# A change to a kernel

A Trainium2 kernel in raw Bass. Each change is traced through the code before it is run; then its result is given, and at the end why.

## The inputs

From the reference program:

~~~python
kernel_name = 'mk_gnn_ffn_d1_gnn_r8_eb9bb8'
~~~

The reference program's inputs, by name, type and shape:

~~~text
x: float32 [6250, 256]
src: int32 [100000]
dst: int32 [100000]
edge_weight: float32 [100000]
L0_gnn_Wq1: float32 [256, 256]
L0_gnn_bq1: float32 [256]
L0_gnn_Wk1: float32 [256, 256]
L0_gnn_bk1: float32 [256]
L0_gnn_Wv1: float32 [256, 256]
L0_gnn_bv1: float32 [256]
L0_gnn_We1: float32 [1, 256]
L0_gnn_Wskip1: float32 [256, 256]
L0_gnn_bskip1: float32 [256]
L0_gnn_Wbeta1: float32 [768, 1]
L0_gnn_Wq2: float32 [256, 256]
L0_gnn_bq2: float32 [256]
L0_gnn_Wk2: float32 [256, 256]
L0_gnn_bk2: float32 [256]
L0_gnn_Wv2: float32 [256, 256]
L0_gnn_bv2: float32 [256]
L0_gnn_We2: float32 [1, 256]
L0_gnn_Wskip2: float32 [256, 256]
L0_gnn_bskip2: float32 [256]
L0_gnn_Wbeta2: float32 [768, 1]
L0_ffn_gate_w: float32 [256, 8]
L0_ffn_gate_b: float32 [8]
L0_ffn_w1: float32 [8, 256, 1024]
L0_ffn_b1: float32 [8, 1024]
L0_ffn_w2: float32 [8, 1024, 256]
L0_ffn_b2: float32 [8, 256]
~~~

## The kernel

This version passes the check below. Parts that the changes do not touch are left out, as marked.

~~~python
from contextlib import ExitStack
import numpy as np
import concourse.bass as bass
from concourse import mybir
F32 = mybir.dt.float32
I32 = mybir.dt.int32
ALU = mybir.AluOpType
ACT = mybir.ActivationFunctionType
AX = mybir.AxisListType.X
ds = bass.ds
P = 128
NODES, EDGES, D, HEADS = 6250, 100000, 256, 8
HD = D // HEADS
LAYERS = 3
J = 4
SE = P * J
SUPER = -(-EDGES // SE)
# ... lines 18 to 27 stand in the diff
QX = 2 * D + HEADS
BIG = 1e30
HUGE = 1e38
SCALE = float(HD) ** -0.5
FAR = 1 << 20
START = 1
EXPERTS, FF = 8, 1024
CAP = max(1, -(-5 * NODES // (4 * EXPERTS)))
# ... lines 36 to 42 stand in the diff
    def at(self, iteration):
        assert self.n in (0, self.per), (self.n, self.per)
        self.base, self.n = iteration * self.per + self.start, 0
    def inc(self, ins):
        self.n += 1
        ins.then_inc(self.sem, 1)
    def wait(self):
        self.eng.wait_ge(self.sem, self.base + self.n)
    def link(self, ins):
        self.inc(ins)
        self.wait()
KB = 13
KACT = 4
SEMAPHORES = ""
def build(nc, a, out):
    dram = lambda name, shape, dt=F32: nc.dram_tensor(name, shape, dt, kind="Internal").ap()
# ... lines 59 to 66 stand in the diff
    y_dram = dram("y_dram", (EXPERTS * 2 * HALF, D))
    with ExitStack() as ctx:
        def sb(name, shape, dt=F32):
            return ctx.enter_context(nc.sbuf_tensor("s_" + name, shape, dt))
# ... lines 71 to 74 left out
        psQ = pb("psQ", [P, 4, 512])
        psG = pb("psG", [P, 512])
# ... lines 77 to 83 stand in the diff
        iota_c = sb("iota_c", [P, 1])
        ident = sb("ident", [P, P])
        tri = sb("tri", [P, P])
        ones = sb("ones", [P, P])
        selA = sb("selA", [PB, HEADS])
# ... lines 89 to 119 stand in the diff
        lhs2 = sb("lhs2", [HEADS, U, HEADS])
        ccol = sb("ccol", [PB, 1])
        gd = sb("gd", [PB, 1])
# ... lines 123 to 134 stand in the diff
        rden = sb("rden", [P, 2, HEADS])
# ... lines 136 to 140 left out
        mv = sb("mv", [P, 2, 2])
# ... lines 142 to 148 stand in the diff
            n = int(np.prod(shape))
            assert at + n <= room, (at, n)
            names = " ".join(f"d{i}" for i in range(len(shape)))
            flat = of[:, at:at + n]
            if dt is not None:
                flat = flat.bitcast(dt)
            if len(shape) == 1:
                return flat, at + n
            return flat.rearrange(f"p ({names}) -> p {names}",
                                  **{f"d{i}": x for i, x in enumerate(shape)}), at + n
# ... lines 159 to 164 left out
        dloc, o = view(o, 2, SE)
        res2, o = view(o, 2, SE + 1)
# ... lines 167 to 187 stand in the diff
        qxb, o = view(o, 2, QX)
# ... lines 189 to 202 left out
        kv_in = [[sem(f"kv_in_{r}_{i}") for i in range(U)] for r in range(2)]
        q_in = [sem(f"q_in_{i}") for i in range(U)]
# ... lines 205 to 208 left out
        pst = [sem(f"proj_stored_{i}") for i in range(2)]
# ... lines 210 to 234 stand in the diff
        NGATE = NBLK * EXPERTS
# ... lines 236 to 243 left out
        run, o = view(o, NBLK, EXPERTS, of=accT, room=ACCN)
# ... lines 245 to 248 left out
        base, o = view(o, NBLK, of=accT, room=ACCN)
# ... lines 250 to 263 left out
        xsc, _ = view(o, EU, D)
        yb, _ = view(o1, CT, D)
# ... lines 266 to 537 left out
        def _(sp):
            sp.dma_start(lastI[0:KH, :], a["last"].to_broadcast([KH, SUPER - 1])).then_inc(s["last_in"], 16)
            sp.wait_ge(s["steps_ready"], 1)
            for g in range(2):
                for h in range(HEADS):
                    sp.dma_start(res_dram[g * KH * HEADS + h:(g + 1) * KH * HEADS:HEADS, :],
                                 res2[0:KH, g, :]).then_inc(s["setup_st"], 16)
                for i in range(3):
                    sp.dma_start(meta_dram[i:i + 1, g * KH:(g + 1) * KH].rearrange("a k -> k a"),
# ... lines 547 to 553 stand in the diff
            sp.wait_ge(s["setup_st"], 2 * (HEADS + 3) * 16 + 16)
# ... lines 555 to 563 left out
            with sp.Fori(0, LAYERS) as l:
# ... lines 565 to 569 left out
                sp.dma_start(we_bc[:, :], a["we"][ds(l, 1), :].to_broadcast([P, D])).then_inc(s["w_in"], 16)
# ... lines 571 to 573 left out
                with sp.Fori(0, PAIRS) as m:
                    for r in range(2):
                        sp.wait_ge(s["tr_done"], l * NBLK + m * 2 + r + 1)
                        sp.dma_start(hb[:, r, :], h_dram[ds((m * 2 + r) * P, P), :]).then_inc(hb_in[r], 16)
# ... lines 578 to 595 stand in the diff
                with sp.Fori(0, LOOPS) as m:
                    for r in range(EU):
                        sp.wait_ge(s["hout_ready"], l * PAIRS + m * EU + r + 1)
                        sp.dma_start(xr[:, r, :, :], qx_dram[ds((m * EU + r) * 2 * P, 2 * P), 0:D]
                                     .rearrange("(n p) d -> p n d", n=2)).then_inc(xr_in[r], 16)
# ... lines 601 to 611 stand in the diff
            pool.iota(part_i[:, 1:3], [[KH, 2]], base=0, channel_multiplier=1).then_inc(s["iotas"], 1)
            pool.iota(sel_i[0:PB, 0:HEADS], [[-1, HEADS]], base=0, channel_multiplier=1).then_inc(s["iotas"], 1)
            pool.iota(sel_i[0:PB, HEADS:HEADS + U], [[-HEADS, U]], base=0, channel_multiplier=1
                      ).then_inc(s["iotas"], 1)
            pool.iota(sel_i[0:HEADS, HEADS + U:], [[0, U], [1, HEADS]], base=0, channel_multiplier=-1
                      ).then_inc(s["iotas"], 1)
            pool.memset(ones[:, :], 1.0).then_inc(s["iotas"], 1)
            pool.memset(Us[:, :], 0.0).then_inc(s["iotas"], 1)
            pool.memset(G[:, :, :, :, :].rearrange("p r i j n -> p (r i j n)"), 0.0).then_inc(s["zeros"], 1)
            pool.wait_ge(s["zeros"], 1)
            ZW = 2 * U * J * P
            flat_slots = slots_dram.rearrange("(p r) d -> p (r d)", p=P)
            for i in range(ZERO_DMAS):
                pool.dma_start(flat_slots[:, i * ZW:(i + 1) * ZW], G[:, :, :, :, :].rearrange(
                    "p r i j n -> p (r i j n)")).then_inc(s["zero_st"], 16)
            pool.wait_ge(s["t_ready"], 1)
            for g in range(2):
                for name, dst in (("dst", rawI), ("src", srcR), ("ew", ewF)):
                    pool.indirect_dma_start(dst[0:KH, g, :], None, a[name],
                                            bass.IndirectOffsetOnAxis(ap=tI[0:KH, g:g + 1], axis=0)
# ... lines 632 to 637 left out
            with pool.Fori(0, LAYERS) as l:
# ... lines 639 to 643 left out
                pool.memset(accT[:, :], 0.0).then_inc(s["acc_zero"], 1)
                with pool.Fori(0, PAIRS) as m:
                    for r in range(2):
                        pool.wait_ge(s["pout"], l * NBLK + m * 2 + r + 1)
                        pool.dma_start(kv_dram[ds((m * 2 + r) * P, P), :], kvb[:, r, :]).then_inc(pst[r], 16)
                        pool.dma_start(qx_dram[ds((m * 2 + r) * P, P), :], qxb[:, r, :]).then_inc(pst[r], 16)
# ... lines 650 to 670 stand in the diff
                        pool.wait_ge(s["hout_ready"], l * PAIRS + m * EU + r + 1 + EU)
# ... lines 672 to 675 left out
        def _(act):
# ... lines 677 to 681 left out
            act.wait_ge(s["zero_st"], ZERO_DMAS * 16)
            with act.Fori(0, LAYERS) as l:
                with act.Fori(0, PAIRS) as m:
                    for r in range(2):
                        gi = l * NBLK + m * 2 + r
                        act.wait_ge(s["tr_done"], gi + 1 + 2)
# ... lines 688 to 734 stand in the diff
                        act.wait_ge(s["z_ready"], l * PAIRS + m * EU + r + 1)
                        act.activation(ez[:, :], zc[:, :], ACT.Exp, scale=-1.0).then_inc(s["z_exp"], 1)
            moe_act(act)
        @block.tensor
        def _(pe):
            pe.wait_ge(s["steps_ready"], 1)
            for g in range(2):
                for i, arr in enumerate((srcF, dloc, ewF)):
                    bank = (psQ[:, 0, :], psQ[:, 1, :], psQ[:, 2, :], psQ[:, 3, :], psG[:, :], psA[:, :])[3 * g + i]
                    for j in range(J):
                        last = pe.transpose(bank[:, j * P:j * P + KH], arr[0:KH, g, j:SE:J], ident[0:KH, 0:KH])
                    last.then_inc(s["setup_t"], 1)
            pe.wait_ge(s["setup_done"], 1)
            with pe.Fori(0, LAYERS) as l:
                pe.wait_ge(s["w_in"], (l + 1) * (7 * 16))
                held(pe)
                with pe.Fori(0, PAIRS) as m:
                    for r in range(2):
# ... lines 753 to 755 left out
                        for c in range(2):
                            last = pe.transpose(psG[:, c * P:(c + 1) * P], hb[:, r, c * P:(c + 1) * P], ident[:, :])
                        last.then_inc(s["tr_done"], 1)
                        pe.wait_ge(s["hT_done"], gi + 1 + START)
                        pe.wait_ge(s["ev_done"], gi + 1)
                        for half in range(2):
                            for c in range(2):
                                last = pe.matmul(psQ[:, 2 * r + half, :], hT[:, r, c, :],
# ... lines 764 to 833 stand in the diff
        def _(dve):
            setup = Chain(dve, s["setup_chain"])
# ... lines 836 to 887 left out
            r_first, r_last, r_blk, cont, whole, t0, t1, t2, t3, crs = [x[0:HEADS, :] for x in row]
# ... lines 889 to 896 stand in the diff
            dve.tensor_scalar(dn8[:, :], cont, 1.0, BIG, ALU.subtract, ALU.mult)
            dve.tensor_scalar(dd8[:, :], whole, 1.0, BIG, ALU.subtract, ALU.mult)
# ... lines 899 to 930 left out
            with dve.Fori(0, LAYERS) as l:
# ... lines 932 to 936 left out
                def project(m, first):
                    for r in range(2):
# ... lines 939 to 944 left out
                        dve.tensor_tensor(qxb[:, r, 0:2 * D], psQ[:, 2 * r + 1, :], bias_bc[:, 2 * D:],
                                          ALU.add).then_inc(s["ev_done"], 1)
                        dve.wait_ge(s["ev_done"], gi + 1 + 2)
                        pc.link(dve.tensor_tensor(qprod, qxb[:, r, D:2 * D], we_bc[:, :], ALU.mult))
                        dve.tensor_reduce(qxb[:, r, 2 * D:QX], qprod.rearrange("p (h d) -> p h d", h=HEADS),
                                          AX, ALU.add).then_inc(s["pout"], 1)
# ... lines 951 to 971 stand in the diff
                    cb.at(bn.g)
                    dve.wait_ge(s["res_in"], (bn.g + 1) * 16)
                    dve.wait_ge(s["at_done"], bn.g + 1)
                    cb.link(dve.tensor_tensor_scan(F1[:, :], res[:, 0:SE], psT[0:PB, :], -BIG, ALU.add, ALU.max))
# ... lines 976 to 984 stand in the diff
                def maxima_3(bn):
                    dve.wait_ge(s["max_down"], bn.g + 1)
                    cb.link(dve.tensor_copy(ccol[:, :], psB[0:PB, 32:33]))
                    cb.link(dve.tensor_tensor_scan(F2[:, :], res[:, 0:SE], psT[0:PB, :], ccol[:, 0:1],
                                                   ALU.add, ALU.max))
                    cb.inc(dve.tensor_tensor_scan(M[:, ::-1], res[:, SE:0:-1], F2[:, ::-1], -BIG,
                                                  ALU.add, ALU.max))
                    cb.wait()
                    dve.sem_inc(s["scanned"], 1)
                    cb.inc(dve.tensor_tensor(Dm[:, :], psT[0:PB, :], M[:, :], ALU.subtract))
                    cb.inc(dve.tensor_tensor(gd[:, :], ccol[:, :], M[:, 0:1], ALU.subtract))
                def maxima_4(bn):
                    cb.inc(dve.tensor_scalar(crossOH[:, :], iota_r[0:PB, :], crossc[:, ds(bn.B, 1)], None,
                                             ALU.is_equal))
# ... lines 999 to 1048 stand in the diff
                ep = Chain(dve, s["ep_chain"], 12)
                with dve.Fori(0, LOOPS) as m:
                    for r in range(EU):
                        it = l * PAIRS + m * EU + r
# ... lines 1053 to 1059 stand in the diff
                        ep.inc(dve.tensor_tensor(tew[:, :, :], two[:, :, :, HD + 1], rden[:, :, :], ALU.mult))
                        ep.link(dve.tensor_tensor(split(ov), two[:, :, :, 0:HD], bc(rden[:, :, :]), ALU.mult))
# ... lines 1062 to 1114 left out
~~~

## The check

Each version is built for the chip and then run in the instruction-level simulator with its race detector on. The run must end, and the outputs must be finite and agree with the reference within bounds. A version can fail by a data race, a semaphore race, a deadlock, NaN or inf, wrong values, a read of memory that it has not written, or a refusal by the build. The simulator fills memory that was never written with NaN and refuses most reads of bytes that still belong to an earlier tile.

## Change 1, to the kernel above

~~~diff
--- before.py
+++ after.py
@@ -18,10 +18,13 @@
 NBLK = 50
 REAL_BLK = -(-NODES // P)
 NPAD = NBLK * P
-U = 4
+U = 5
 STEPS = -(-(SUPER + REAL_BLK - 1) // U) * U
 NB = STEPS // U
-KH = STEPS // 2
+RS = 2 * U
+LAG = 7
+KH = -(-STEPS // 2)
+SLOTS = 2 * KH
 PB = U * HEADS
 AW = HD + 2
 QW = D + HEADS
@@ -36,7 +39,7 @@
 CAPP = 1024
 CT = CAPP // P
 HALF = 489
-assert NB % 2 == 1 and NBLK % 10 == 0 and 2 * HALF >= CAP and STEPS % 2 == 0
+assert NB % 2 == 1 and NBLK % 10 == 0 and 2 * HALF >= CAP
 class Chain:
     def __init__(self, eng, sem, per=None, start=0):
         self.eng, self.sem, self.per, self.start, self.base, self.n = eng, sem, per, start, start, 0
@@ -59,8 +62,8 @@
     h_dram = dram("h_dram", (NPAD, D))
     kv_dram = dram("kv_dram", (NPAD, 2 * D))
     qx_dram = dram("qx_dram", (NPAD, QX))
-    res_dram = dram("res_dram", (STEPS * HEADS, SE + 1))
-    meta_dram = dram("meta_dram", (4, STEPS))
+    res_dram = dram("res_dram", (SLOTS * HEADS, SE + 1))
+    meta_dram = dram("meta_dram", (4, SLOTS))
     x2_dram = dram("x2_dram", (NPAD, D))
     xn_dram = dram("xn_dram", (NPAD, D))
     slots_dram = dram("slots_dram", (EXPERTS * CAPP, D))
@@ -77,7 +80,6 @@
         psA = pb("psA", [P, 512])
         psT = pb("psT", [P, 512])
         psB = pb("psB", [P, 512])
-        iota_i = sb("iota_i", [P, SUPER], I32)
         part_i = sb("part_i", [P, 4], I32)
         sel_i = sb("sel_i", [P, HEADS + U + U * HEADS], I32)
         iota_r = sb("iota_r", [P, P])
@@ -89,31 +91,29 @@
         selB = sb("selB", [PB, U])
         selD = sb("selD", [HEADS, U, HEADS])
         e8 = sb("e8", [P, EXPERTS])
-        srcI = sb("srcI", [P, STEPS, J], I32)
-        ndl = sb("ndl", [P, STEPS, J])
-        ewT = sb("ewT", [P, STEPS, J])
-        dn8 = sb("dn8", [HEADS, STEPS])
-        dd8 = sb("dd8", [HEADS, STEPS])
-        blkI = sb("blkI", [1, STEPS], I32)
+        srcI = sb("srcI", [P, SLOTS, J], I32)
+        ndl = sb("ndl", [P, SLOTS, J])
+        ewT = sb("ewT", [P, SLOTS, J])
+        dn8 = sb("dn8", [HEADS, SLOTS])
+        dd8 = sb("dd8", [HEADS, SLOTS])
+        blkI = sb("blkI", [1, SLOTS], I32)
         crossc = sb("crossc", [PB, NB])
         accT = sb("acc", [P, NBLK * HEADS * AW])
         acc = accT[:, :].rearrange("p (b h w) -> p b h w", b=NBLK, h=HEADS)
+        accF = accT[:, :].rearrange("p (b w) -> p b w", b=NBLK)
         RING = 2 * U * J * 2 * D
         ringT = sb("ring", [P, RING])
         kv = ringT[:, :].rearrange("p (r s j w) -> p r s j w", r=2, s=U, j=J)
         G = sb("G", [P, 2, U, J, P])
         OH = sb("OH", [P, 2, J, P])
         qring = sb("qring", [P, U, QW])
-        prod = sb("prod", [P, 2, J, D])
-        al1 = sb("al1", [P, 2, J, HEADS])
-        al2 = sb("al2", [P, 2, J, HEADS])
+        prod = sb("prod", [P, J, HEADS, HD + 1])
         alpha = sb("alpha", [P, 2, J, U, HEADS])
         res = sb("res", [PB, SE + 1])
         F1 = sb("F1", [PB, SE])
         F2 = sb("F2", [PB, SE])
         M = sb("M", [PB, SE])
-        Dm = sb("Dm", [PB, SE])
-        pT = sb("pT", [PB, SE])
+        Dm, pT = F1, F2
         LB = sb("LB", [PB, U])
         Us = sb("Us", [HEADS, U + 1])
         cc = sb("cc", [HEADS, U])
@@ -123,12 +123,11 @@
         gx = sb("gx", [PB, 1])
         gm = sb("gm", [PB, PB])
         crossOH = sb("crossOH", [PB, P])
-        pB = sb("pB", [P, J, U, HEADS])
-        fB = sb("fB", [P, U, HEADS])
+        pB = sb("pB", [P, 2, J, U, HEADS])
+        fB = sb("fB", [P, 2, U, HEADS])
         W = sb("W", [P, 2, J, HEADS, AW])
         idxb = sb("idxb", [P, 2, U, J], I32)
         we_bc = sb("we_bc", [P, D])
-        wb_bc = sb("wb_bc", [P, 3, D])
         wA = sb("wA", [P, D])
         wB = sb("wB", [P, D])
         den = sb("den", [P, 2, HEADS])
@@ -142,7 +141,6 @@
         ve = sb("ve", [P, 2])
         sd = sb("sd", [P, 2])
         rstd = sb("rstd", [P, 2])
-        lastI = sb("lastI", [P, SUPER - 1], I32)
         tI = sb("tI", [P, 2], I32)
         small3 = sb("small3", [P, 2, 3])
         def view(at, *shape, of=ringT, room=RING, dt=None):
@@ -167,21 +165,24 @@
         posA, o = view(o, SUPER - 1)
         cmpT, o = view(o, SUPER - 1)
         kcol, o = view(o, 2)
+        iota_i, o = view(o, SUPER, dt=I32)
+        lastI, o = view(o, SUPER - 1, dt=I32)
         tcol, o = view(o, 2)
         nbc, o = view(o, 2)
         o += o % 2
         row = [None] * 10
         for i in range(10):
-            row[i], _ = view(i * STEPS, STEPS, of=accT, room=NBLK * HEADS * AW)
+            row[i], _ = view(i * SLOTS, SLOTS, of=accT, room=NBLK * HEADS * AW)
         EU = 5
         ACCN = NBLK * HEADS * AW
-        o = 10 * STEPS
+        o = 10 * SLOTS
         lx, o = view(o, EU, 2, D, of=accT, room=ACCN)
         ly, o = view(o, EU, 2, D, of=accT, room=ACCN)
         lh, o = view(o, EU, 2, D, of=accT, room=ACCN)
         o = 0
         wcat, o = view(o, 2, 4 * D)
         bias_bc, o = view(o, 4 * D)
+        wb_bc, o = view(o, 3, D)
         hb, o = view(o, 2, D)
         hT, o = view(o, 2, 2, P)
         kvb, o = view(o, 2, 2 * D)
@@ -210,25 +211,36 @@
         PAIRS = NBLK // 2
         LOOPS = PAIRS // EU
         class Batch:
-            def __init__(self, l, B, par, half):
-                self.B, self.par = B, par
-                self.g = l * NB + B
-                self.use = l * ((NB + 1) // 2 if par == 0 else NB // 2) + half
-            def k(self, i):
-                return self.B * U + i
-            def n(self, i):
-                return self.g * U + i
+            def __init__(self, l, m, c):
+                self.B, self.r = m * 2 + c, c % 2
+                self.g = l * NB + self.B
+                self.use = l * ((NB + 1 - self.r) // 2) + (m + c // 2)
+        class Step:
+            def __init__(self, batch, i):
+                self.batch, self.i, self.r, self.use = batch, i, batch.r, batch.use
+                self.k, self.n = batch.B * U + i, batch.g * U + i
         def edge_loop(eng, l, body):
-            body(Batch(l, 0, 0, 0), None)
-            with eng.Fori(0, NB // 2) as m:
-                body(Batch(l, m * 2 + 1, 1, m), Batch(l, m * 2, 0, m))
-                body(Batch(l, m * 2 + 2, 0, m + 1), Batch(l, m * 2 + 1, 1, m))
-            body(None, Batch(l, NB - 1, 0, NB // 2))
+            def run(m, c, inside=False):
+                def batch(d):
+                    return Batch(l, m, c + d) if inside or 0 <= c + d < NB else None
+                def step(d):
+                    b = batch(d // U)
+                    return None if b is None else Step(b, d % U)
+                body(step, batch)
+            loops = (NB - 3) // 2
+            for c in range(-1, 2):
+                run(0, c)
+            with eng.Fori(0, loops) as m:
+                for c in range(2, 4):
+                    run(m, c, True)
+            for c in range(2 + 2 * loops, NB + 2):
+                run(0, c)
         def rounds(eng, n, body):
             body(0, True)
             with eng.Fori(1, n) as m:
                 body(m, False)
         ZERO_DMAS = EXPERTS * CAPP * D // (P * 2 * U * J * P)
+        split = lambda x: x.rearrange("p n (h d) -> p n h d", h=HEADS)
         flat3 = lambda x: x.rearrange("p b e -> p (b e)")
         def held(eng):
             eng.sem_inc(s["held"], 1)
@@ -547,7 +559,7 @@
                                  small3[0:KH, g, i:i + 1], allow_slow_non_contiguous=True).then_inc(s["setup_st"], 16)
             sp.wait_ge(s["setup_st"], 2 * (HEADS + 3) * 16)
             for i in range(3):
-                sp.dma_start(row[i][0:HEADS, :], meta_dram[i:i + 1, :].to_broadcast([HEADS, STEPS])
+                sp.dma_start(row[i][0:HEADS, :], meta_dram[i:i + 1, :].to_broadcast([HEADS, SLOTS])
                              ).then_inc(s["rows_in"], 16)
             sp.wait_ge(s["rows_ready"], 1)
             sp.dma_start(meta_dram[3:4, :], row[9][0:1, :]).then_inc(s["setup_st"], 16)
@@ -578,18 +590,17 @@
                 for r in range(2):
                     sp.wait_ge(pst[r], (l + 1) * (PAIRS * 32))
                 held(sp)
-                def body(an, bn):
+                def body(step, batch):
+                    an = batch(0)
                     if an is None:
                         return
-                    blocks = []
-                    for i in range(U):
-                        blocks.append(sp.value_load(blkI[0:1, ds(an.k(i), 1)], min_val=0,
-                                                    max_val=NBLK - 1))
-                    for i, b in enumerate(blocks):
-                        sp.wait_ge(s["q_ready"], (an.n(i) + 1) * 2)
-                        sp.dma_start(qring[:, i, :], qx_dram[ds(b * P, P), 2 * D - D:QX]).then_inc(q_in[i], 16)
+                    steps = [step(i) for i in range(U)]
+                    blocks = [sp.value_load(blkI[0:1, ds(x.k, 1)], min_val=0, max_val=NBLK - 1) for x in steps]
+                    for x, b in zip(steps, blocks):
+                        sp.wait_ge(s["q_ready"], (x.n + 1) * 2)
+                        sp.dma_start(qring[:, x.i, :], qx_dram[ds(b * P, P), D:QX]).then_inc(q_in[x.i], 16)
                     sp.wait_ge(s["scanned"], an.g + START)
-                    sp.dma_start(res[:, :], res_dram[ds(an.k(0) * HEADS, PB), :]).then_inc(s["res_in"], 16)
+                    sp.dma_start(res[:, :], res_dram[ds(steps[0].k * HEADS, PB), :]).then_inc(s["res_in"], 16)
                 edge_loop(sp, l, body)
                 sp.wait_ge(s["acc_done"], (l + 1) * STEPS + START)
                 held(sp)
@@ -601,11 +612,13 @@
             moe_sync(sp)
         @block.gpsimd
         def _(pool):
-            for name, n in (("q_ready", 2 * U), ("agg_done", 2 * U), ("v_used", 2 * U), ("qb_free", 2), ("tr_done", 2),
+            for name, n in (("q_ready", 2 * U), ("agg_done", RS), ("v_used", RS), ("k_used", 2), ("et_done", 2),
+                            ("w_dve", RS), ("w_act", RS), ("scaled", RS), ("tr_done", 2),
                             ("mm_done", 2), ("ev_done", 2), ("hout_ready", EU), ("ln_done", EU), ("y_mm", 2 * CT),
                             ("y_ev", 2), ("fo_done", EU)):
                 pool.sem_inc(s[name], n)
-            for name in ("scanned", "hT_done", "pb_done", "w_dve", "acc_done", "oh_done", "chain_B", "act_B", "h_cp"):
+            for name in ("scanned", "hT_done", "pb_done", "alpha_ready", "acc_done", "oh_done", "chain_B", "act_B",
+                         "h_cp"):
                 pool.sem_inc(s[name], START)
             pool.iota(iota_i[:, :], [[1, SUPER]], base=0, channel_multiplier=0).then_inc(s["iotas"], 1)
             pool.iota(part_i[:, 0:1], [[1, 1]], base=0, channel_multiplier=1).then_inc(s["iotas"], 1)
@@ -650,21 +663,23 @@
                 for r in range(2):
                     pool.wait_ge(pst[r], (l + 1) * (PAIRS * 32))
                 held(pool)
-                def body(an, bn):
+                def body(step, batch):
+                    an = batch(0)
                     if an is None:
                         return
                     for i in range(U):
-                        pool.wait_ge(s["v_used"], an.n(i) + 1)
-                        held(pool)
-                        pool.tensor_copy(idxb[:, an.par, i, :], srcI[:, ds(an.k(i), 1), :].rearrange(
-                            "p k j -> p (k j)")).then_inc(s["idx_done"], 1)
-                        pool.wait_ge(s["idx_done"], an.n(i) + 1)
+                        x = step(i)
+                        pool.wait_ge(s["v_used"], x.n + 1)
+                        if i == 0:
+                            held(pool)
+                            pool.tensor_copy(idxb[:, an.r, :, :], srcI[:, ds(x.k, U), :]).then_inc(s["idx_done"], 1)
+                            pool.wait_ge(s["idx_done"], an.g + 1)
                         held(pool)
                         for j in range(J):
                             pool.indirect_dma_start(
-                                kv[:, an.par, i, j, :], None, kv_dram,
-                                bass.IndirectOffsetOnAxis(ap=idxb[:, an.par, i, j:j + 1], axis=0)
-                            ).then_inc(kv_in[an.par][i], 16)
+                                kv[:, an.r, i, j, :], None, kv_dram,
+                                bass.IndirectOffsetOnAxis(ap=idxb[:, an.r, i, j:j + 1], axis=0)
+                            ).then_inc(kv_in[an.r][i], 16)
                 edge_loop(pool, l, body)
                 with pool.Fori(0, LOOPS) as m:
                     for r in range(EU):
@@ -688,47 +703,67 @@
                         act.wait_ge(s["mm_done"], gi + 1)
                         act.activation(hT[:, r, :, :].rearrange("p c t -> p (c t)"), psG[:, 0:D], ACT.Copy
                                        ).then_inc(s["hT_done"], 1)
-                def build_G(an, i):
-                    act.wait_ge(s["agg_done"], an.n(i) + 1)
+                def build_G(x):
+                    act.wait_ge(s["agg_done"], x.n + 1)
                     for j in range(J):
-                        act.activation(G[:, an.par, i, j, :], iota_r[:, :], ACT.Abs,
-                                       bias=ndl[:, ds(an.k(i), 1), j]).then_inc(s["g_abs"], 1)
-                    act.wait_ge(s["g_abs"], (an.n(i) + 1) * J)
-                    flat = G[:, an.par, i, :, :].rearrange("p j n -> p (j n)")
+                        act.activation(G[:, x.r, x.i, j, :], iota_r[:, :], ACT.Abs,
+                                       bias=ndl[:, ds(x.k, 1), j]).then_inc(s["g_abs"], 1)
+                    act.wait_ge(s["g_abs"], (x.n + 1) * J)
+                    flat = G[:, x.r, x.i, :, :].rearrange("p j n -> p (j n)")
                     act.activation(flat, flat, ACT.Relu, bias=1.0, scale=-1.0).then_inc(s["g_ready"], 1)
-                def copy_OH(an, i):
-                    act.wait_ge(s["gt_done"], an.n(i) + 1)
-                    act.wait_ge(s["q_ready"], an.n(i) * 2 - 2 + 2 * U)
-                    act.activation(OH[:, i % 2, :, :].rearrange("p j e -> p (j e)"), psG[:, :], ACT.Copy
+                def copy_OH(x):
+                    act.wait_ge(s["gt_done"], x.n + 1)
+                    act.wait_ge(s["q_ready"], x.n * 2 - 2 + 2 * U)
+                    act.activation(OH[:, x.i % 2, :, :].rearrange("p j e -> p (j e)"), psG[:, :], ACT.Copy
                                    ).then_inc(s["oh_done"], 1)
-                def body(an, bn):
-                    if an is not None:
-                        build_G(an, 0)
-                        build_G(an, 1)
-                        for i in range(U - 1):
-                            copy_OH(an, i)
-                            if i + 2 < U:
-                                build_G(an, i + 2)
-                    if bn is not None:
-                        act.wait_ge(s["chain_B"], bn.g * KB + 10 + START)
-                        act.wait_ge(s["pb_done"], bn.g + START)
-                        act.activation(pT[:, :], Dm[:, :], ACT.Exp, scale=SCALE).then_inc(s["act_B"], 1)
-                        act.wait_ge(s["chain_B"], bn.g * KB + 11 + START)
-                        act.activation(gx[:, :], gd[:, :], ACT.Exp, scale=SCALE).then_inc(s["act_B"], 1)
-                    if an is not None:
-                        copy_OH(an, U - 1)
-                    if bn is not None:
-                        act.wait_ge(s["pb_done"], bn.g + 1 + START)
-                        act.wait_ge(s["w_dve"], bn.g * U + START)
-                        act.wait_ge(s["acc_done"], bn.g * U + START)
-                        act.activation(pB[:, :, :, :].rearrange("p j s h -> p (j s h)"),
-                                       psB[:, 128:128 + J * PB], ACT.Copy).then_inc(s["act_B"], 1)
-                        act.activation(fB[:, :, :].rearrange("p s h -> p (s h)"), psB[:, 64:64 + PB], ACT.Copy,
-                                       bias=1.0).then_inc(s["act_B"], 1)
-                        act.wait_ge(s["act_B"], bn.g * KACT + KACT + START)
-                        for i in range(U):
-                            act.wait_ge(s["agg_done"], bn.n(i) - 1 + 2 * U)
-                            act.activation(W[:, i % 2, :, :, HD], pB[:, :, i, :], ACT.Copy).then_inc(s["w_act"], 1)
+                def edge_term(x):
+                    act.wait_ge(s["alpha_ready"], x.n + START)
+                    for jj in range(2):
+                        act.wait_ge(s["k_used"], x.n * 2 + jj + 1 + 2)
+                        for j in (2 * jj, 2 * jj + 1):
+                            last = act.activation(prod[:, j, :, HD], psQ[:, j, D:QW], ACT.Copy,
+                                                  scale=ewT[:, ds(x.k, 1), j])
+                        last.then_inc(s["et_done"], 1)
+                def exponentials(bn):
+                    act.wait_ge(s["chain_B"], bn.g * KB + 10 + START)
+                    act.wait_ge(s["pb_done"], bn.g + START)
+                    act.activation(pT[:, :], Dm[:, :], ACT.Exp, scale=SCALE).then_inc(s["act_B"], 1)
+                    act.wait_ge(s["chain_B"], bn.g * KB + 11 + START)
+                    act.activation(gx[:, :], gd[:, :], ACT.Exp, scale=SCALE).then_inc(s["act_B"], 1)
+                def copy_weights(bn):
+                    act.wait_ge(s["pb_done"], bn.g + 1 + START)
+                    for name in ("w_dve", "w_act", "scaled"):
+                        act.wait_ge(s[name], bn.g * U - U + RS)
+                    act.activation(pB[:, bn.r, :, :, :].rearrange("p j s h -> p (j s h)"),
+                                   psB[:, 128:128 + J * PB], ACT.Copy).then_inc(s["act_B"], 1)
+                    act.activation(fB[:, bn.r, :, :].rearrange("p s h -> p (s h)"), psB[:, 64:64 + PB], ACT.Copy,
+                                   bias=1.0).then_inc(s["act_B"], 1)
+                def weight_column(x):
+                    act.wait_ge(s["act_B"], x.batch.g * KACT + 3 + START)
+                    act.wait_ge(s["agg_done"], x.n - 1 + RS)
+                    act.activation(W[:, x.i % 2, :, :, HD], pB[:, x.r, :, x.i, :], ACT.Copy).then_inc(s["w_act"], 1)
+                def keep_sums(x):
+                    b = act.value_load(blkI[0:1, ds(x.k, 1)], min_val=0, max_val=NBLK - 1)
+                    here = accF[:, ds(b, 1), :].rearrange("p b w -> p (b w)")
+                    act.wait_ge(s["agg_done"], x.n + 1 + RS)
+                    held(act)
+                    act.activation(here, psA[:, 0:HEADS * AW], ACT.Copy).then_inc(s["acc_done"], 1)
+                def body(step, batch):
+                    for i in range(U):
+                        if step(i):
+                            edge_term(step(i))
+                        if i == 1 and batch(-1):
+                            exponentials(batch(-1))
+                        if i == 2 and batch(-1):
+                            copy_weights(batch(-1))
+                        if step(i - LAG - 1):
+                            keep_sums(step(i - LAG - 1))
+                        if step(i - LAG):
+                            weight_column(step(i - LAG))
+                        if step(i + 2):
+                            build_G(step(i + 2))
+                        if step(i + 2):
+                            copy_OH(step(i + 2))
                 edge_loop(act, l, body)
                 with act.Fori(0, LOOPS) as m:
                     for r in range(EU):
@@ -764,70 +799,79 @@
                                                  wcat[:, c, half * 2 * D:(half + 1) * 2 * D],
                                                  start=(c == 0), stop=(c == 1))
                         last.then_inc(s["mm_done"], 1)
-                def turn_G(an, i):
-                    pe.wait_ge(s["g_ready"], an.n(i) + 1)
-                    pe.wait_ge(s["oh_done"], an.n(i) + START)
+                def turn_G(x):
+                    pe.wait_ge(s["g_ready"], x.n + 1)
+                    pe.wait_ge(s["oh_done"], x.n + START)
                     for j in range(J):
-                        last = pe.transpose(psG[:, j * P:(j + 1) * P], G[:, an.par, i, j, :], ident[:, :])
+                        last = pe.transpose(psG[:, j * P:(j + 1) * P], G[:, x.r, x.i, j, :], ident[:, :])
                     last.then_inc(s["gt_done"], 1)
-                def expand_q(an, i):
-                    pe.wait_ge(s["oh_done"], an.n(i) + 1 + START)
-                    pe.wait_ge(q_in[i], (an.g + 1) * 16)
+                def expand_q(x):
+                    pe.wait_ge(s["oh_done"], x.n + 1 + START)
+                    pe.wait_ge(q_in[x.i], (x.batch.g + 1) * 16)
                     for jj in range(2):
-                        pe.wait_ge(s["qb_free"], an.n(i) * 2 + jj + 1)
+                        pe.wait_ge(s["et_done"], x.n * 2 + jj + 1)
                         for j in (2 * jj, 2 * jj + 1):
-                            last = pe.matmul(psQ[:, j, 0:QW], OH[:, i % 2, j, :], qring[:, i, :],
+                            last = pe.matmul(psQ[:, j, 0:QW], OH[:, x.i % 2, j, :], qring[:, x.i, :],
                                              start=True, stop=True)
                         last.then_inc(s["q_ready"], 1)
-                def body(an, bn):
-                    if an is not None:
-                        turn_G(an, 0)
-                        turn_G(an, 1)
-                        expand_q(an, 0)
-                    if bn is not None:
-                        pe.wait_ge(s["alpha_ready"], (bn.g + 1) * U)
-                        pe.wait_ge(s["chain_B"], bn.g * KB + START)
-                        for j in range(J):
-                            last = pe.transpose(psT[0:PB, j:SE:J], alpha[:, bn.par, j, :, :].rearrange(
-                                "p s h -> p (s h)"), ident[:, :])
-                        last.then_inc(s["at_done"], 1)
-                    if an is not None:
-                        turn_G(an, 2)
-                        expand_q(an, 1)
-                    if bn is not None:
-                        pe.wait_ge(s["act_B"], bn.g * KACT + START)
-                        pe.wait_ge(s["chain_B"], bn.g * KB + 2 + START)
-                        held(pe)
-                        pe.matmul(psB[0:HEADS, 0:U], selA[:, :], LB[:, :], start=True, stop=True
-                                  ).then_inc(s["max_up"], 1)
-                        pe.wait_ge(s["chain_B"], bn.g * KB + 5 + START)
-                        held(pe)
-                        pe.matmul(psB[0:PB, 32:33], lhs2[:, :, :].rearrange("a s h -> a (s h)"), ones[0:HEADS, 0:1],
-                                  start=True, stop=True).then_inc(s["max_down"], 1)
-                    if an is not None:
-                        for i in range(2, U):
-                            if i + 1 < U:
-                                turn_G(an, i + 1)
-                            expand_q(an, i)
-                    if bn is not None:
-                        pe.wait_ge(s["chain_B"], bn.g * KB + KB + START)
-                        held(pe)
-                        pe.matmul(psB[:, 64:64 + PB], crossOH[:, :], gm[:, :], start=True, stop=True)
-                        pe.wait_ge(s["act_B"], bn.g * KACT + 1 + START)
-                        held(pe)
-                        for j in range(J):
-                            last = pe.transpose(psB[:, 128 + j * PB:128 + (j + 1) * PB], pT[:, j:SE:J],
-                                                ident[0:PB, 0:PB])
-                        last.then_inc(s["pb_done"], 1)
-                        for i in range(U):
-                            pe.wait_ge(s["w_dve"], bn.n(i) + 1 + START)
-                            pe.wait_ge(s["w_act"], bn.n(i) + 1)
-                            pe.wait_ge(s["acc_done"], bn.n(i) + START)
-                            for j in range(J):
-                                last = pe.matmul(psA[:, 0:HEADS * AW], G[:, bn.par, i, j, :],
-                                                 W[:, i % 2, j, :, :].rearrange("p h w -> p (h w)"),
-                                                 start=(j == 0), stop=(j == J - 1))
-                            last.then_inc(s["agg_done"], 1)
+                def turn_scores(bn):
+                    pe.wait_ge(s["alpha_ready"], (bn.g + 1) * U + START)
+                    pe.wait_ge(s["chain_B"], bn.g * KB + START)
+                    held(pe)
+                    for j in range(J):
+                        last = pe.transpose(psT[0:PB, j:SE:J], alpha[:, bn.r, j, :, :].rearrange(
+                            "p s h -> p (s h)"), ident[:, :])
+                    last.then_inc(s["at_done"], 1)
+                def maxima_up(bn):
+                    pe.wait_ge(s["act_B"], bn.g * KACT + START)
+                    pe.wait_ge(s["chain_B"], bn.g * KB + 2 + START)
+                    held(pe)
+                    pe.matmul(psB[0:HEADS, 0:U], selA[:, :], LB[:, :], start=True, stop=True
+                              ).then_inc(s["max_up"], 1)
+                def maxima_down(bn):
+                    pe.wait_ge(s["chain_B"], bn.g * KB + 5 + START)
+                    held(pe)
+                    pe.matmul(psB[0:PB, 32:33], lhs2[:, :, :].rearrange("a s h -> a (s h)"), ones[0:HEADS, 0:1],
+                              start=True, stop=True).then_inc(s["max_down"], 1)
+                def turn_weights(bn):
+                    pe.wait_ge(s["chain_B"], bn.g * KB + KB + START)
+                    held(pe)
+                    pe.matmul(psB[:, 64:64 + PB], crossOH[:, :], gm[:, :], start=True, stop=True)
+                    pe.wait_ge(s["act_B"], bn.g * KACT + 1 + START)
+                    held(pe)
+                    for j in range(J):
+                        last = pe.transpose(psB[:, 128 + j * PB:128 + (j + 1) * PB], pT[:, j:SE:J],
+                                            ident[0:PB, 0:PB])
+                    last.then_inc(s["pb_done"], 1)
+                def add_up(x):
+                    b = pe.value_load(blkI[0:1, ds(x.k, 1)], min_val=0, max_val=NBLK - 1)
+                    here = accF[:, ds(b, 1), :].rearrange("p b w -> p (b w)")
+                    pe.wait_ge(s["w_dve"], x.n + 1 + RS)
+                    pe.wait_ge(s["w_act"], x.n + 1 + RS)
+                    pe.wait_ge(s["acc_done"], x.n + START)
+                    for j in range(J):
+                        pe.matmul(psA[:, 0:HEADS * AW], G[:, x.r, x.i, j, :],
+                                  W[:, x.i % 2, j, :, :].rearrange("p h w -> p (h w)"), start=(j == 0), stop=False)
+                    pe.wait_ge(s["scaled"], x.n + 1 + RS)
+                    held(pe)
+                    pe.matmul(psA[:, 0:HEADS * AW], ident[:, :], here, start=False, stop=True
+                              ).then_inc(s["agg_done"], 1)
+                def body(step, batch):
+                    for i in range(U):
+                        if step(i + 1):
+                            expand_q(step(i + 1))
+                        if step(i + 2):
+                            turn_G(step(i + 2))
+                        if i == U - 1 and batch(0):
+                            turn_scores(batch(0))
+                        if i == 0 and batch(-1):
+                            maxima_down(batch(-1))
+                        if i == 1 and batch(-1):
+                            turn_weights(batch(-1))
+                        if step(i - LAG):
+                            add_up(step(i - LAG))
+                        if i == U - 1 and batch(0):
+                            maxima_up(batch(0))
                 edge_loop(pe, l, body)
             moe_pe(pe)
         @block.vector
@@ -889,8 +933,8 @@
             dve.wait_ge(s["rows_in"], 3 * 16)
             dve.tensor_copy(blkI[:, :], r_blk[0:1, :])
             dve.memset(cont[:, 0:1], 0.0)
-            setup.link(dve.tensor_tensor(cont[:, 1:], r_blk[:, 1:], r_blk[:, :STEPS - 1], ALU.is_equal))
-            setup.link(dve.tensor_tensor(t0[:, 1:], r_first[:, 1:], r_last[:, :STEPS - 1], ALU.is_equal))
+            setup.link(dve.tensor_tensor(cont[:, 1:], r_blk[:, 1:], r_blk[:, :SLOTS - 1], ALU.is_equal))
+            setup.link(dve.tensor_tensor(t0[:, 1:], r_first[:, 1:], r_last[:, :SLOTS - 1], ALU.is_equal))
             setup.link(dve.tensor_tensor(cont[:, 1:], cont[:, 1:], t0[:, 1:], ALU.mult))
             setup.link(dve.tensor_tensor(whole, r_first, r_last, ALU.is_equal))
             setup.link(dve.tensor_tensor(whole, whole, cont, ALU.mult))
@@ -951,21 +995,19 @@
                 rounds(dve, PAIRS, project)
                 dve.wait_ge(s["acc_zero"], l + 1)
                 dve.wait_ge(s["cross_in"], U * 16)
-                def scores(an, i):
+                def scores(x):
+                    dve.wait_ge(s["alpha_ready"], x.n + START)
                     for jj in range(2):
-                        dve.wait_ge(s["q_ready"], an.n(i) * 2 + jj + 1 + 2 * U)
+                        dve.wait_ge(s["q_ready"], x.n * 2 + jj + 1 + 2 * U)
                         if jj == 0:
-                            dve.wait_ge(kv_in[an.par][i], (an.use + 1) * (16 * J))
+                            dve.wait_ge(kv_in[x.r][x.i], (x.use + 1) * (16 * J))
                         jr = slice(2 * jj, 2 * jj + 2)
-                        dve.tensor_tensor(prod[:, i % 2, jr, :], psQ[:, jr, 0:D], kv[:, an.par, i, jr, 0:D], ALU.mult)
-                        dve.tensor_tensor(al2[:, i % 2, jr, :], psQ[:, jr, D:QW],
-                                          ewT[:, ds(an.k(i), 1), jr].rearrange("p k j -> p (k j)").unsqueeze(2)
-                                          .to_broadcast([P, 2, HEADS]), ALU.mult).then_inc(s["qb_free"], 1)
-                    dve.wait_ge(s["qb_free"], (an.n(i) + 1) * 2 + 2)
-                    dve.tensor_reduce(al1[:, i % 2, :, :], prod[:, i % 2, :, :].rearrange("p j (h d) -> p j h d", h=HEADS),
-                                      AX, ALU.add).then_inc(s["chain_A"], 1)
-                    dve.wait_ge(s["chain_A"], an.n(i) + 1)
-                    dve.tensor_tensor(alpha[:, an.par, :, i, :], al1[:, i % 2, :, :], al2[:, i % 2, :, :], ALU.add
+                        dve.tensor_tensor(prod[:, jr, :, 0:HD], split(psQ[:, jr, 0:D]),
+                                          split(kv[:, x.r, x.i, jr, 0:D]), ALU.mult).then_inc(s["k_used"], 1)
+                def reduce_scores(x):
+                    dve.wait_ge(s["k_used"], (x.n + 1) * 2 + 2)
+                    dve.wait_ge(s["et_done"], (x.n + 1) * 2 + 2)
+                    dve.tensor_reduce(alpha[:, x.r, :, x.i, :], prod[:, :, :, :], AX, ALU.add
                                       ).then_inc(s["alpha_ready"], 1)
                 cb = Chain(dve, s["chain_B"], KB, START)
                 def maxima_1(bn):
@@ -976,9 +1018,9 @@
                     cb.inc(dve.tensor_scalar(LB[:, :], selB[:, :], F1[:, SE - 1:SE], None, ALU.mult))
                 def maxima_2(bn):
                     dve.wait_ge(s["max_up"], bn.g + 1)
-                    cb.link(dve.tensor_tensor_scan(Us[:, 1:], dd8[:, ds(bn.k(0), U)], psB[0:HEADS, 0:U], Us[:, 0:1],
+                    cb.link(dve.tensor_tensor_scan(Us[:, 1:], dd8[:, ds(bn.B * U, U)], psB[0:HEADS, 0:U], Us[:, 0:1],
                                                    ALU.add, ALU.max))
-                    cb.link(dve.tensor_tensor(cc[:, :], Us[:, 0:U], dn8[:, ds(bn.k(0), U)], ALU.add))
+                    cb.link(dve.tensor_tensor(cc[:, :], Us[:, 0:U], dn8[:, ds(bn.B * U, U)], ALU.add))
                     cb.inc(dve.tensor_tensor(lhs2[:, :, :], selD[:, :, :],
                                              cc[:, :].unsqueeze(2).to_broadcast([HEADS, U, HEADS]), ALU.mult))
                     cb.inc(dve.tensor_copy(Us[:, 0:1], Us[:, U:U + 1]))
@@ -999,50 +1041,40 @@
                     dve.wait_ge(s["act_B"], bn.g * KACT + 2 + START)
                     cb.inc(dve.scalar_tensor_tensor(gm[:, :], ident[0:PB, 0:PB], gx[:, 0:1], ident[0:PB, 0:PB],
                                                     ALU.mult, ALU.subtract))
-                def weigh(bn, i):
-                    dve.wait_ge(s["act_B"], bn.g * KACT + 3 + START)
-                    dve.wait_ge(s["agg_done"], bn.n(i) - 1 + 2 * U)
-                    dve.tensor_tensor(W[:, i % 2, :, :, 0:HD],
-                                      kv[:, bn.par, i, :, D:2 * D].rearrange("p j (h d) -> p j h d", h=HEADS),
-                                      pB[:, :, i, :].unsqueeze(3).to_broadcast([P, J, HEADS, HD]), ALU.mult
+                def weigh(x):
+                    dve.wait_ge(s["act_B"], x.batch.g * KACT + 3 + START)
+                    dve.wait_ge(s["agg_done"], x.n - 1 + RS)
+                    dve.tensor_tensor(W[:, x.i % 2, :, :, 0:HD], split(kv[:, x.r, x.i, :, D:2 * D]),
+                                      pB[:, x.r, :, x.i, :].unsqueeze(3).to_broadcast([P, J, HEADS, HD]), ALU.mult
                                       ).then_inc(s["v_used"], 1)
-                    dve.tensor_tensor(W[:, i % 2, :, :, HD + 1], pB[:, :, i, :],
-                                      ewT[:, ds(bn.k(i), 1), :].rearrange("p k j -> p (k j)").unsqueeze(2)
+                    dve.tensor_tensor(W[:, x.i % 2, :, :, HD + 1], pB[:, x.r, :, x.i, :],
+                                      ewT[:, ds(x.k, 1), :].rearrange("p k j -> p (k j)").unsqueeze(2)
                                       .to_broadcast([P, J, HEADS]), ALU.mult).then_inc(s["w_dve"], 1)
-                def add_up(bn, i):
-                    b = dve.value_load(blkI[0:1, ds(bn.k(i), 1)], min_val=0, max_val=NBLK - 1)
+                def rescale(x):
+                    b = dve.value_load(blkI[0:1, ds(x.k, 1)], min_val=0, max_val=NBLK - 1)
                     here = acc[:, ds(b, 1), :, :].rearrange("p b h w -> p (b h) w")
-                    dve.wait_ge(s["act_B"], bn.g * KACT + 4 + START)
-                    dve.wait_ge(s["acc_done"], bn.n(i) + START)
-                    dve.tensor_tensor(here, here, fB[:, i, :].unsqueeze(2).to_broadcast([P, HEADS, AW]), ALU.mult
-                                      ).then_inc(s["scaled"], 1)
-                    dve.wait_ge(s["scaled"], bn.n(i) + 1)
-                    dve.wait_ge(s["agg_done"], bn.n(i) + 1 + 2 * U)
-                    dve.tensor_tensor(here, here, psA[:, 0:HEADS * AW].rearrange("p (h w) -> p h w", h=HEADS),
-                                      ALU.add).then_inc(s["acc_done"], 1)
-                def body(an, bn):
-                    if an is not None:
-                        scores(an, 0)
-                    if bn is not None:
-                        maxima_1(bn)
-                    if an is not None:
-                        scores(an, 1)
-                    if bn is not None:
-                        maxima_2(bn)
-                    if an is not None:
-                        for i in range(2, U - 1):
-                            scores(an, i)
-                    if bn is not None:
-                        maxima_3(bn)
-                    if an is not None:
-                        scores(an, U - 1)
-                    if bn is not None:
-                        maxima_4(bn)
-                        weigh(bn, 0)
-                        for i in range(U):
-                            if i + 1 < U:
-                                weigh(bn, i + 1)
-                            add_up(bn, i)
+                    dve.wait_ge(s["act_B"], x.batch.g * KACT + 4 + START)
+                    dve.wait_ge(s["acc_done"], x.n + START)
+                    dve.tensor_tensor(here, here, fB[:, x.r, x.i, :].unsqueeze(2).to_broadcast([P, HEADS, AW]),
+                                      ALU.mult).then_inc(s["scaled"], 1)
+                def body(step, batch):
+                    for i in range(U):
+                        if step(i):
+                            scores(step(i))
+                        if i == 0 and batch(-1):
+                            maxima_2(batch(-1))
+                        if step(i - LAG):
+                            weigh(step(i - LAG))
+                        if step(i):
+                            reduce_scores(step(i))
+                        if i == 1 and batch(-1):
+                            maxima_4(batch(-1))
+                        if step(i - LAG):
+                            rescale(step(i - LAG))
+                        if i == 0 and batch(-1):
+                            maxima_3(batch(-1))
+                        if i == U - 1 and batch(0):
+                            maxima_1(batch(0))
                 edge_loop(dve, l, body)
                 dve.wait_ge(s["acc_done"], (l + 1) * STEPS + START)
                 held(dve)
@@ -1053,7 +1085,6 @@
                         ep.at(it)
                         two = acc[:, ds((m * EU + r) * 2, 2), :, :]
                         bc = lambda x: x.unsqueeze(3).to_broadcast([P, 2, HEADS, HD])
-                        split = lambda x: x.rearrange("p n (h d) -> p n h d", h=HEADS)
                         over = lambda w: w[:, :].unsqueeze(1).to_broadcast([P, 2, D])
                         ep.link(dve.tensor_scalar(den[:, :, :], two[:, :, :, HD], 1e-16, None, ALU.add))
                         ep.link(dve.reciprocal(rden[:, :, :], den[:, :, :]))
~~~

### Trace

1. Diff by hunk.
- Constants: U 4→5, RS = 10, LAG = 7, KH = ceil(STEPS/2), SLOTS = 2·KH.
- `res_dram`, `meta_dram` and the step tables widen to SLOTS. `iota_i`, `lastI` and `wb_bc` become ring views.
- `prod` becomes [P,J,HEADS,33]. `al1` and `al2` go. `Dm, pT = F1, F2`. `pB` and `fB` get a parity axis. W stays [P,2,...].
- `Batch`, `Step` and `edge_loop` are rewritten, with a lag.
- SP and Pool bodies are re-indexed, and semaphore starts change (agg_done, v_used, w_dve, w_act and scaled start at RS).
- ACT gains `edge_term`, `keep_sums` and `weight_column`. PE gains the `ident` matmul that adds `here` in psA. DVE loses its add into acc.

2. Sizes. SUPER = 196, REAL_BLK = 49, their sum less one is 244, STEPS = 245, NB = 49 (odd), KH = 123, SLOTS = 246, PB = 40. psB uses columns 0:5, 32, 64:104 and 128:288, all inside 512. The psA row is 8·34 = 272 columns, inside one bank.

3. SBUF space, bytes per partition.
- Large buffers: accT 54400, ring 81920, G 20480, OH 4096, qring 5280, prod 4224, alpha 1280, res 2052, F1/F2/M 6144, pB and fB 1600, W 8704. Subtotal 190180.
- srcI/ndl/ewT 11808, dn8/dd8/blkI 2952, crossc 196, the five 128-wide buffers 2560, we_bc/wA/wB 3072, idxb 160. Subtotal 210928.
- The printed small buffers add about 1072, giving 212000 against about 208 KiB. Lines 136–140 are left out, so a refusal for space is possible but cannot be shown.

4. Loop coverage. `loops` = (49-3)//2 = 23. The prologue runs c = -1, 0, 1; the loop covers 2..47; the tail covers 48, 49, 50. At c=-1, i=3 turns G for step 0, and i=4 expands step 0 and turns step 1. In the middle, d = -8 gives batch c-2. At c=50, add_up(step(-6)) at i=1 is batch 48, i=4, and keep_sums for it falls at i=2. `use` counts 25 even and 24 odd batches per layer. All steps are covered once.

5. Does the score path close? expand_q(n) waits `et_done` ≥ 2n+jj+1 with start 2, so the previous step's same half has been read by ACT. ACT waited on `k_used`, so DVE has read it too. `edge_term` waits `alpha_ready` ≥ n+1 before it overwrites prod column HD, and the reduce waits both k_used and et_done. This path is ordered.

6. F1 as Dm and F2 as pT: maxima_4 waits `act_B` + 2, after the ACT read of Dm, before the next maxima_1 writes F1. pT is read by the PE transposes, and the next maxima_3 waits `max_down`, a later PE matmul. The Trainium skill (TensorE: Matmul & The Clock Gate) states that matmuls complete in program order, so this closes.

7. U is now odd. Which two-deep buffers are indexed by `x.i % 2`? They are OH and W. Steps i=4 and the next batch's i=0 both take index 0, so consecutive steps share a buffer at each batch boundary. With U=4 the parity alternated.

8. OH: copy_OH(n+1) waits q_ready ≥ 2(n+1)-2+10, which covers expansions through n-1 only. It also waits `gt_done` ≥ n+2. On PE, expand_q(n) is issued before turn_G(n+1) (`expand_q(step(i + 1))`, then `turn_G(step(i + 2))`). In-order PE completion therefore makes gt_done cover the read of OH by step n.

9. W on ACT: weight_column(n+1) waits agg_done ≥ n+10, which is steps 0..n-1. In the same slot `keep_sums(step(i - LAG - 1))` comes first and waits agg_done ≥ n+1+10. ACT therefore writes only after add_up(n) is complete.

10. W on DVE: weigh(n+1) has `dve.wait_ge(s["agg_done"], x.n - 1 + RS)`. Take steps 4 and 5 of layer 0. weigh(5) waits agg_done ≥ 5-1+10 = 14. The start is 10, so 14 is reached after add_up 0..3. add_up(4) reads `W[:, x.i % 2, ...]` = W[:,0], and weigh(5) writes W[:,0] as i=0. Its own agg_done increment would give 15, which is not awaited.

11. Does another wait order them? weigh(5) is batch 1, i=0, hence body c=2, slot i=2; add_up(4) is at slot i=1 of that body.
- `act_B` ≥ 1·4+3+1 comes from copy_weights(1). That waits pb_done, incremented by turn_weights, which PE issues before add_up(4) in slot 1. Its w_dve, w_act and scaled waits ask for 10, the initial value.
- ACT's keep_sums(4), which does wait on add_up(4), comes after copy_weights in slot 2.
- DVE's scores at slot 2 need q_ready from `expand_q(step(i + 1))`, issued at slot 1 ahead of add_up(4), and kv_in, whose Pool wait on v_used is satisfied ten steps back.
- rescale(4) at slot 1 waits acc_done ≥ 4+1, so only step 3 has been kept. rescale(5), which waits for step 4 to be kept, follows weigh(5).
- The scaled wait in add_up(4) runs from DVE to PE, the wrong direction.

Nothing orders the DVE write after the PE read. The same holds for the write of column HD+1, and it repeats at every batch boundary within a layer (steps 9/10 and on).

12. Could the W write be in another place than the read? Both slices are parity 0; PE reads all of `W[:, x.i % 2, j, :, :]` for four j, DVE writes 0:HD of every j. They overlap.

13. Remaining places. G reuse: build_G(n) waits agg_done ≥ n+1, so step n-10 is done, which matches the ten slots. psA: add_up(n) waits acc_done ≥ n+1, after keep_sums(n-1). acc: `here` is rescaled, read by PE after `scaled`, then rewritten by ACT after agg_done. These are ordered.

14. Zero fill: ZERO_DMAS = 2097152 // 655360 = 3 (3.2 rounded down), with ZW = 5120, so 15360 of 16384 columns per partition are zeroed. Rows with row%64 ≥ 60 stay unwritten unless a token lands there. With U=4 it was 4·4096 = 16384 exactly. The MoE readers are left out, but unfilled slots would probably give NaN, later than the edge loop of layer 0. Slot 245 padding and the crossc load also rest on unseen lines.

15. Weighing: the W overlap needs no particular data, is unordered from the first batch boundary of layer 0, and comes before any expert phase. The partial zero fill is a second, later fault. The forecast is a data race reported on W between the DVE product and the PE matmuls of the preceding step.

Verdict before the run: it fails with a data race (chance of passing: 3 in 100).

### Result

The version failed with a data race.

~~~text
RaceCondition: Single-core race (core 0)
WRITE(s_W) without proper synchronization with prior op READ(s_W) which is PE instruction #475, but this WRITE is only synchronized with PE instructions through #474.
Prior Instruction I-5519 :  PE Matmult wait:S[acc_done]>=R[PE_tmp_5516] out=[dt.float32@psA_set:[[512, 128], [1, 272]]] in=[dt.float32@s_W_set:[[2176, 128], [1, 272]], dt.float32@s_G_set+2048:[[5120, 128], [1, 128]]] start_tensor_calc=True stop_tensor_calc=False tile_size=(128, 128) tile_position=(0, 0) 
Current Instruction I-7969 : DVE TensorTensor wait:S[agg_done]>=R[DVE_tmp_7966] out=[dt.float32@s_W_set:[[2176, 128], [34, 32], [1, 32]]] in=[dt.float32@s_ring_set+10496:[[20480, 128], [512, 4], [1, 256]], dt.float32@s_pB_set+160:[[320, 128], [40, 4], [1, 8], [0, 32]]] op=AluOpType.mult  update:S[v_used]++1
~~~

## Trying a fix

Step 10 found it. Read PE #475 is add_up(4), `s_G+2048` (r=0, i=4, j=0); the DVE write with `s_ring_set+10496` and `s_pB_set+160` is weigh(5), r=1, i=0. W needs batch-aware alternation; OH shares the index. Step 14's incomplete zero fill is mended too.

~~~diff
--- before.py
+++ after.py
@@ -219,4 +219,5 @@
             def __init__(self, batch, i):
                 self.batch, self.i, self.r, self.use = batch, i, batch.r, batch.use
+                self.p = (batch.r * U + i) % 2
                 self.k, self.n = batch.B * U + i, batch.g * U + i
         def edge_loop(eng, l, body):
@@ -240,5 +241,5 @@
             with eng.Fori(1, n) as m:
                 body(m, False)
-        ZERO_DMAS = EXPERTS * CAPP * D // (P * 2 * U * J * P)
+        ZERO_DMAS = -(-EXPERTS * CAPP * D // (P * 2 * U * J * P))
         split = lambda x: x.rearrange("p n (h d) -> p n h d", h=HEADS)
         flat3 = lambda x: x.rearrange("p b e -> p (b e)")
@@ -633,9 +634,9 @@
             pool.memset(G[:, :, :, :, :].rearrange("p r i j n -> p (r i j n)"), 0.0).then_inc(s["zeros"], 1)
             pool.wait_ge(s["zeros"], 1)
-            ZW = 2 * U * J * P
+            ZW = EXPERTS * CAPP * D // (P * ZERO_DMAS)
             flat_slots = slots_dram.rearrange("(p r) d -> p (r d)", p=P)
             for i in range(ZERO_DMAS):
                 pool.dma_start(flat_slots[:, i * ZW:(i + 1) * ZW], G[:, :, :, :, :].rearrange(
-                    "p r i j n -> p (r i j n)")).then_inc(s["zero_st"], 16)
+                    "p r i j n -> p (r i j n)")[:, 0:ZW]).then_inc(s["zero_st"], 16)
             pool.wait_ge(s["t_ready"], 1)
             for g in range(2):
@@ -715,5 +716,5 @@
                     act.wait_ge(s["gt_done"], x.n + 1)
                     act.wait_ge(s["q_ready"], x.n * 2 - 2 + 2 * U)
-                    act.activation(OH[:, x.i % 2, :, :].rearrange("p j e -> p (j e)"), psG[:, :], ACT.Copy
+                    act.activation(OH[:, x.p, :, :].rearrange("p j e -> p (j e)"), psG[:, :], ACT.Copy
                                    ).then_inc(s["oh_done"], 1)
                 def edge_term(x):
@@ -742,5 +743,5 @@
                     act.wait_ge(s["act_B"], x.batch.g * KACT + 3 + START)
                     act.wait_ge(s["agg_done"], x.n - 1 + RS)
-                    act.activation(W[:, x.i % 2, :, :, HD], pB[:, x.r, :, x.i, :], ACT.Copy).then_inc(s["w_act"], 1)
+                    act.activation(W[:, x.p, :, :, HD], pB[:, x.r, :, x.i, :], ACT.Copy).then_inc(s["w_act"], 1)
                 def keep_sums(x):
                     b = act.value_load(blkI[0:1, ds(x.k, 1)], min_val=0, max_val=NBLK - 1)
@@ -812,5 +813,5 @@
                         pe.wait_ge(s["et_done"], x.n * 2 + jj + 1)
                         for j in (2 * jj, 2 * jj + 1):
-                            last = pe.matmul(psQ[:, j, 0:QW], OH[:, x.i % 2, j, :], qring[:, x.i, :],
+                            last = pe.matmul(psQ[:, j, 0:QW], OH[:, x.p, j, :], qring[:, x.i, :],
                                              start=True, stop=True)
                         last.then_inc(s["q_ready"], 1)
@@ -852,5 +853,5 @@
                     for j in range(J):
                         pe.matmul(psA[:, 0:HEADS * AW], G[:, x.r, x.i, j, :],
-                                  W[:, x.i % 2, j, :, :].rearrange("p h w -> p (h w)"), start=(j == 0), stop=False)
+                                  W[:, x.p, j, :, :].rearrange("p h w -> p (h w)"), start=(j == 0), stop=False)
                     pe.wait_ge(s["scaled"], x.n + 1 + RS)
                     held(pe)
@@ -1045,8 +1046,8 @@
                     dve.wait_ge(s["act_B"], x.batch.g * KACT + 3 + START)
                     dve.wait_ge(s["agg_done"], x.n - 1 + RS)
-                    dve.tensor_tensor(W[:, x.i % 2, :, :, 0:HD], split(kv[:, x.r, x.i, :, D:2 * D]),
+                    dve.tensor_tensor(W[:, x.p, :, :, 0:HD], split(kv[:, x.r, x.i, :, D:2 * D]),
                                       pB[:, x.r, :, x.i, :].unsqueeze(3).to_broadcast([P, J, HEADS, HD]), ALU.mult
                                       ).then_inc(s["v_used"], 1)
-                    dve.tensor_tensor(W[:, x.i % 2, :, :, HD + 1], pB[:, x.r, :, x.i, :],
+                    dve.tensor_tensor(W[:, x.p, :, :, HD + 1], pB[:, x.r, :, x.i, :],
                                       ewT[:, ds(x.k, 1), :].rearrange("p k j -> p (k j)").unsqueeze(2)
                                       .to_broadcast([P, J, HEADS]), ALU.mult).then_inc(s["w_dve"], 1)
~~~

Consecutive steps now alternate across batches, so the `agg_done` wait through step n-2 covers the last reader of the same W half. Between layers DVE waits for all of `acc_done`, so the repeated half is safe. Four zero transfers of 4096 columns make exactly 16384, and G's 5120 zero columns suffice. No memory is added. The remaining risk is in left-out code: padding slot 245, the `crossc` load, or the views moved into the ring. Chance of passing: 82 in 100.

The patched version failed with a data race.

~~~text
RaceCondition: Single-core race (core 0)
READ(s_Us) without proper synchronization with prior op WRITE(s_Us) which is DVE instruction #605, but this READ is only synchronized with DVE instructions through #602.
Prior Instruction I-7795 : DVE TensorScalarPtr out=[dt.float32@s_Us_set+1:[[6, 8], [1, 5]]] in=[dt.float32@s_dd8_set:R[DVE_tmp_7800][[246, 8], [1, 5]], dt.float32@s_Us_set:[[6, 8], [1, 1]], dt.float32@psB_set:[[512, 8], [1, 5]]] op0=AluOpType.add reverse0=False op1=AluOpType.max reverse1=False apply_transpose=False is_tensor_scalar_addr=False is_scalar_tensor_tensor=True is_tensor_tensor_scan=True negate_second_output=False  update:S[chain_B]++1
Current Instruction I-7805 : DVE TensorTensor out=[dt.float32@s_cc_set:[[5, 8], [1, 5]]] in=[dt.float32@s_Us_set:[[6, 8], [1, 5]], dt.float32@s_dn8_set:R[DVE_tmp_7806][[246, 8], [1, 5]]] op=AluOpType.add  update:S[chain_B]++1
~~~

### A second try, on top of the first

The W race is gone; a fault that it hid shows. The message's READ in DVE I-7805 is the `cc` sum of maxima_2; WRITE #605 is its `Us` scan. Only `cb.at(bn.g)` in maxima_1 sets the chain's base, once per traced batch. maxima_2 now lies in the next body. The traced c=2 therefore keeps prologue batch 1's base, although its batch is 2m+1; from m=1 the `chain_B` target is long passed. Only `max_up` still orders it, up to LB: #602, then two score products, then #605. The tail similarly inherits a base built on the ended loop's m. The change's `edge_loop` split and `maxima_2(batch(-1))` set this off. The base must be rebuilt from this batch without resetting n=2; doing so in maxima_2 also serves maxima_3 and maxima_4.

~~~diff
--- before.py
+++ after.py
@@ -1019,4 +1019,5 @@
                     cb.inc(dve.tensor_scalar(LB[:, :], selB[:, :], F1[:, SE - 1:SE], None, ALU.mult))
                 def maxima_2(bn):
+                    cb.base = bn.g * KB + START
                     dve.wait_ge(s["max_up"], bn.g + 1)
                     cb.link(dve.tensor_tensor_scan(Us[:, 1:], dd8[:, ds(bn.B * U, U)], psB[0:HEADS, 0:U], Us[:, 0:1],
~~~

Each batch makes 2, 4, 5 and 2 increments, in all 13 = KB, and maxima_2 starts at n=2. Its targets then become this batch's base plus 3 and onward, each produced just before its wait, so no deadlock arises. The `at` assertion still sees 13. No space or instruction is added beyond register arithmetic. A later fault in expert or setup lines left out remains possible. Chance of passing: 83 in 100.

The patched version passed the check.

The passing run confirms that the index alternation and the rebuilt chain base cure the two reported races; the patched version was not run on a chip. The aim of the change is kept. The zero-fill and `OH` hunks were not tested alone. The `OH` hunk was not needed for order, because the `gt_done` wait of step 8 already covered that reuse, and it adds no wait. The base assignment in `maxima_2` serves the tail as well.

## Why change 1 failed

The first rule is a count in the code: for a two-deep buffer, a reuse wait that covers steps through n-2 is enough by itself only if consecutive steps use different halves. Before the change, `U` = 4 ended a batch on half 1 and began the next on half 0.

The second rule concerns tracing: a `Chain` keeps its base as a Python value, so the base in force at each `link` must be that of the batch which the `link` serves. A base carried into a loop from code traced before it stays at the earlier batch in every iteration. Before the change, `maxima_1` and `maxima_2` were traced in the same body for the same `bn`, so `cb.at(bn.g)` came first each time.

A chip could be harmed: per the Trainium skill's "Trainium Architecture — The Big Picture", engines run in parallel and only semaphores order them, so DVE can overwrite weights not yet read.

The trace in hindsight. The forecast for change 1 was right. Steps 7, 10 and 11 decided it: the repeated index at the batch boundary, the wait that misses the preceding step, and the search of the other DVE waits. They hold.

The space doubt of step 3, which rested on left-out lines 136–140, is settled: the kernel was built.

The trace did not examine the base of the `cb` chain. Step 4 followed the coverage of the steps through prologue, loop and tail, but not the Python value carried from one traced body into the next. The first fault hid that race, and the second try removed it. The first try placed the remaining risk in left-out code, but this race lay in the printed `maxima_2`, `Chain` and `edge_loop` lines.

Step 14 named a further fault, the partial zero fill: 3 copies of 5120 give 15360 of 16384 columns. The patched version fills all 16384 with 4 copies of 4096. The NaN consequence was never seen in a run and rested on left-out readers.

To carry over. When the steps per batch change from even to odd, follow every two-deep buffer indexed by step-within-batch parity across the batch boundary, and count whether the reuse wait covers the immediately preceding step. When a batch's work is split over loop bodies, check that each wait target kept in Python is, wherever it is used, the target of the batch served there, and rebuild it where it is not. Recheck floor-divided copy counts that contain the same constant.
